# A change to a kernel

A Trainium2 kernel in raw Bass for eight cores. Each change is traced through the code before it is run; then its result is given, and at the end why.

## The inputs

From the reference program:

~~~python
kernel_name = 'mk_seq_postln_d1_jaxref_2048_a1f835'
~~~

The reference program's inputs, by name, type and shape, before any split over the cores:

~~~text
L0_attn_hidden_states: float32 [16, 2048, 2048]
L0_attn_Wq: float32 [2048, 2048]
L0_attn_bq: float32 [2048]
L0_attn_Wk: float32 [2048, 2048]
L0_attn_bk: float32 [2048]
L0_attn_Wv: float32 [2048, 2048]
L0_attn_bv: float32 [2048]
L0_attn_Wo: float32 [2048, 2048]
L0_attn_bo: float32 [2048]
L0_ffn_gate_up_packed: int32 [11264, 256]
L0_ffn_gate_up_scales: float16 [16, 11264]
L0_ffn_down_packed: int32 [2048, 704]
L0_ffn_down_scales: float16 [44, 2048]
~~~

## The kernel

This version passes the check below. Parts that the changes do not touch are left out, as marked.

~~~python
from contextlib import ExitStack
import numpy as np
import ml_dtypes
import concourse.bass as bass
import concourse.mybir as mybir
from concourse.bass_utils import run_bass_kernel_spmd
F32 = mybir.dt.float32
BF16 = mybir.dt.bfloat16
F16 = mybir.dt.float16
U16 = mybir.dt.uint16
AF = mybir.ActivationFunctionType
ALU = mybir.AluOpType
AX = mybir.AxisListType
D = 2048
NH = 16
HD = 128
SEQ = 2048
BATCH = 16
NCORES = 8
SPC = 2
TOK = SPC * SEQ
# ... lines 22 to 35 left out
TTOK = 512
NTT = TOK // TTOK
LN_EPS = 1e-5
RMS_EPS = 1e-6
# ... lines 40 to 53 stand in the diff
        return None
    return DQ_EARLY + k // 8, k % 8
def _segments(qt, c0, c1):
    marks = {c0, c1}
    for c in range(c0, c1, 512):
# ... lines 59 to 79 left out
def _pv_plan(g):
    kmin = max(0, 4 * g - 4)
    plan = [(16, 16 - kmin, 0, 512)]
    for l in range(4):
        if 4 * g + l >= 5:
            plan.append((0, l, 128 * l, 128 * l + 128))
    for kb in range(kmin, 15):
        q1 = 512 if g == 0 else min(512, 128 * (kb - kmin + 1))
# ... lines 88 to 93 stand in the diff
        return M.get(tag, 0)
    nc = bass.Bass("TRN2", target_bir_lowering=False)
    def din(name, shape, dtype):
        return nc.dram_tensor(name, shape, dtype, kind="ExternalInput")
    def scratch(name, shape, dtype):
        kind = "ExternalOutput" if name in dbg else "Internal"
        return nc.dram_tensor(name, shape, dtype, kind=kind)
# ... lines 101 to 115 left out
    y_out = nc.dram_tensor("y", [TOK, D], F32, kind="ExternalOutput")
    s_xb = scratch("s_xb", [TOK, D], BF16)
    s_at = scratch("s_at", [SPC, NH, 128, SEQ], BF16)
# ... lines 119 to 125 stand in the diff
            nc.sbuf_tensor("arena", [128, AR_BYTES // 2], BF16))
        ARENA_ADDR = nc.lookup_mloc(arena_h).addr
        ESZ = {F32: 4, U16: 2, BF16: 2, F16: 2}
        KB = 1024
        class Cur:
            def __init__(self, base):
                self.o = base
            def take(self, nbytes, align=64):
                self.o = (self.o + align - 1) // align * align
                r = self.o
                self.o += nbytes
                return r
        _tn = [0]
        def tile(cur, rows, cols, dtype):
            off = cur.take(cols * ESZ[dtype])
            _tn[0] += 1
            h = nc.alloc_sbuf_tensor_at(f"tl{_tn[0]}", [rows, cols], dtype,
                                        offset=ARENA_ADDR + off)
            return h[:, :]
        R0 = Cur(0)
        c_id16 = tile(R0, 128, 128, BF16)
# ... lines 147 to 163 left out
        RA = Cur(4 * KB)
        a_xt = [tile(RA, 128, 16 * 512, BF16) for _ in range(4)]
        a_w = [{w: tile(RA, 128, 2048, BF16) for w in "kqv"}
               for _ in range(2)]
        a_kt = [tile(RA, 128, 2048, BF16) for _ in range(2)]
        a_qt = [tile(RA, 128, 2048, BF16) for _ in range(2)]
        a_vt = tile(RA, 128, 2176, BF16)
        a_v = [tile(RA, 128, 2176, BF16) for _ in range(2)]
# ... lines 172 to 180 stand in the diff
        dq_s = tile(RA, 128, 1024, U16)
        dq_out = [tile(RA, 128, 4096, BF16) for _ in range(2)]
        assert RA.o <= AR_BYTES, RA.o
        RO = Cur(4 * KB)
        o_wo = tile(RO, 128, 16 * 2048, BF16)
# ... lines 186 to 192 stand in the diff
        o_bo = tile(ROX, 128, 2048, F32)
        assert ROX.o <= AR_BYTES, ROX.o
        RF = Cur(4 * KB)
        x1j_b = tile(RF, 128, 16 * 512, BF16)
        p3_h = tile(RF, 128, NIT * 512, BF16)
        RY = Cur(RF.o)
        dn_pk = [tile(RY, 128, 1024, U16) for _ in range(2)]
# ... lines 200 to 211 left out
        p3_x1j = [x1j_a, x1j_b]
        assert RF2.o <= 180 * KB, RF2.o
        RF3 = Cur(180 * KB)
        p3_x1r = tile(RF3, 128, 2048, F32)
        p3_sg = [tile(RF3, 128, 512, F32) for _ in range(2)]
        assert RF3.o <= 196 * KB, RF3.o
        psa = lambda n, s: ctx.enter_context(nc.psum_tensor(n, s, F32))
        ps_a = psa("ps_a", [128, 2048])
# ... lines 220 to 228 stand in the diff
                __slots__ = ("h", "n", "name")
            c = Ct()
            c.h = ctx.enter_context(nc.semaphore(name))
            c.n = 0
            c.name = name
            return c
        def mark(c, instr, tag=None, k=1):
            instr.then_inc(c.h, k)
            c.n += k
            if tag is not None:
                M2[tag] = c.n
            return c.n
        s_qkv = mksem("s_qkv")
        s_qev = mksem("s_qev")
        s_sc = mksem("s_sc")
        s_mx = mksem("s_mx")
# ... lines 245 to 250 stand in the diff
        s_bq = mksem("s_bq")
# ... lines 252 to 258 left out
        s_ox1 = mksem("s_ox1")
        s_t3 = mksem("s_t3")
        s_v3 = mksem("s_v3")
        s_c3 = mksem("s_c3")
# ... lines 263 to 274 stand in the diff
        d_gust = [mksem(f"d_gust{i}") for i in range(2)]
        d_dnst = [mksem(f"d_dnst{i}") for i in range(2)]
        d_wo = mksem("d_wo")
        d_bo = mksem("d_bo")
# ... lines 279 to 285 stand in the diff
        d_p3wd = [mksem(f"d_p3wd{i}") for i in range(3)]
        d_p3x1r = mksem("d_p3x1r")
        d_out = [mksem(f"d_out{i}") for i in range(4)]
        def droute(tag):
# ... lines 290 to 293 left out
            if f == "poolcst":
# ... lines 295 to 312 stand in the diff
                return d_pk[int(p[1]) % 2]
# ... lines 314 to 325 left out
            if f == "ox":
# ... lines 327 to 334 stand in the diff
                return d_p3wg[int(p[2]) % 2]
# ... lines 336 to 347 left out
        def dmark(instr, tag):
            return mark(droute(tag), instr, tag, 16)
        def dwait(e, tag):
            if tag in SPECIALS:
                for c, t in SPECIALS[tag]:
                    e.wait_ge(c.h, at(t))
            else:
# ... lines 355 to 362 stand in the diff
            for dst_t, src_t in ((c_eps1, eps1), (c_eps2, eps2), (c_neg1, neg1)):
                dmark(e.dma_start(out=dst_t, in_=src_t[:]), "cst")
# ... lines 365 to 415 stand in the diff
                if j == 0:
                    e.wait_ge(s_qkv.h, at(f"qkv:{12 * NHS - 1}"))
                elif j == 1:
                    e.wait_ge(s_sc.h, at(f"sc:{NGS - 1}"))
# ... lines 420 to 425 left out
            def load_ox(n):
# ... lines 427 to 430 left out
                dmark(e.dma_start(out=o_x[n % 2],
                                  in_=x_in[128 * n:128 * n + 128, :]),
                      f"ox:{n}")
            def store_x1(n):
# ... lines 435 to 442 stand in the diff
                    dwait(e, f"at:{NGRP - 1}")
                    dwait(e, f"at:{NGRP - 2}")
                elif tt == 1:
# ... lines 446 to 456 stand in the diff
                if usb >= 2:
                    e.wait_ge(s_t3.h, at(f"p3_gumm:{tt}:{usb - 2}"))
                elif tt >= 1:
                    e.wait_ge(s_t3.h, at(f"p3_gumm:{tt - 1}:{usb + 20}"))
                else:
                    e.wait_ge(s_pv.h, at(f"pv:{NGRP - 1}"))
# ... lines 463 to 476 left out
            def load_wd(tt, k):
                ob, q = divmod(k, 4)
                n = 16 * tt + k
                if n >= 3:
                    pt, pk = divmod(n - 3, 16)
                    e.wait_ge(s_t3.h, at(f"p3_dmm:{pt}:{pk}"))
                if tt == 0:
                    e.wait_ge(d_dnst[0].h, at(f"dn_q0:{ob}"))
# ... lines 485 to 492 stand in the diff
                    out=p3_wd[n % 3].rearrange("p (i c) -> p i c", c=512),
                    in_=src), f"p3_wd:{tt}:{k}")
            def load_x1r(n):
                if n >= 1:
                    e.wait_ge(s_v3.h, at(f"p3_r2:{n - 1}"))
                else:
                    e.wait_ge(s_or1.h, at(f"or1:{NTI - 1}"))
# ... lines 500 to 510 left out
            dmark(e.dma_start(out=o_bo,
                              in_=bo_in[0:1, :].to_broadcast([128, D])), "bo")
            load_ox(1)
            load_oat(0)
            load_oat(1)
# ... lines 516 to 521 stand in the diff
                if n == 8:
# ... lines 523 to 525 left out
            for tt in range(NTT):
# ... lines 527 to 532 stand in the diff
                        store_out(4 * tt - 4 + (usb - 3) // 2)
                    if usb == 12 and tt + 1 < NTT:
# ... lines 535 to 545 left out
        def _(e):
            dmark(e.dma_start(out=c_id16, in_=idm[:]), "poolcst")
            dmark(e.dma_start(out=c_tri, in_=m_tri[:]), "poolcst")
            dmark(e.dma_start(out=c_trisink, in_=m_trisink[:]), "poolcst")
            M2["poolcst"] = d_poolc.n
            def cast_x(k):
                r0 = SEQ + 64 * k
                dmark(e.dma_start(out=s_xb[r0:r0 + 64, :],
# ... lines 554 to 560 stand in the diff
            def load_w(hs, w, part):
                if hs >= 2:
                    e.wait_ge(s_qkv.h, at(f"qkv:{12 * (hs - 2) + 11}"))
                rows = slice(64 * part, 64 * part + 64)
                dmark(e.dma_start(out=a_w[hs % 2][w][rows],
                                  in_=w_h[w][hs % NH][rows]), f"w:{hs}:{w}")
# ... lines 567 to 591 left out
            def dn_load(n):
# ... lines 593 to 598 left out
                else:
                    e.wait_ge(s_omm.h, at(f"omm:{NTI - 1}"))
# ... lines 601 to 622 left out
            def den(gs):
                hs, qt = head_of(gs)
                two = len(_units(qt)) == 2
                e.wait_ge(s_ex.h, at(f"exq:{gs}"))
# ... lines 627 to 634 left out
            def load_wo(t):
                e.wait_ge(s_qkv.h, at(f"qkv:{12 * (NHS - 1) + 3 * t + 2}"))
# ... lines 637 to 695 left out
        def _(e):
            dwait(e, "poolcst")
            def qkv_mm(hs, step):
                j, dc = divmod(step, 16)
                t, wi = divmod(j, 3)
                idx = 12 * hs + j
                if t == 0 and dc == 0:
# ... lines 703 to 712 stand in the diff
                               a_w[hs % 2]["kqv"[wi]][:, 128 * dc:128 * dc + 128],
                               a_xt[t][:, 512 * dc:512 * dc + 512],
# ... lines 715 to 728 stand in the diff
                    e.wait_ge(s_qev.h, at(f"qev:{12 * hs + 10}"))
                q = a_qt[hs % 2][:, 128 * qt:128 * qt + 128]
                for (a, b, key, mask) in _segments(qt, c0, c1):
                    out = dst[:, a - c0:b - c0]
                    if mask is not None:
                        mt = {"tri": c_tri, "trisink": c_trisink}[mask]
                        e.matmul(out, c_id16, mt, start=True, stop=False)
                    ins = e.matmul(out, q,
                                   a_kt[hs % 2][:, key:key + b - a],
                                   start=(mask is None), stop=True)
                mark(s_sc, ins, f"su:{ui}")
                M2[f"sc:{gs}"] = s_sc.n
            def pv(grp, part):
# ... lines 742 to 755 stand in the diff
                    ins = e.matmul(dst[:, q0:q1],
                                   a_v[hs % 2][:, 128 * vb:128 * vb + 128],
                                   a_pt[grp % 2][:, 512 * slot + q0:
                                                 512 * slot + q1],
                                   start=(i == 0), stop=(i == len(plan) - 1),
                                   skip_group_check=True)
# ... lines 762 to 795 stand in the diff
                        c0 = 512 * h + 128 * (n % 4)
                        ins = e.matmul(
                            ps_o[n % 2][:, 512 * ob:512 * ob + 512],
                            at_t[:, c0:c0 + 128],
# ... lines 800 to 805 stand in the diff
                dwait(e, f"p3_x1j:{tt}")
                for usb in range(22):
                    par = usb % 2
                    dwait(e, f"p3_wg:{tt}:{usb}:1")
                    dwait(e, f"p3_wu:{tt}:{usb}:1")
                    for ol in range(2):
                        isl = 2 * usb + ol
                        gdst, udst = SETB[2 * ol], SETB[2 * ol + 1]
                        if isl >= 2:
                            e.wait_ge(s_v3.h, at(f"p3_h:{tt}:{isl - 2}"))
                        elif tt >= 1:
                            e.wait_ge(s_v3.h, at(f"p3_h:{tt - 1}:{isl + 42}"))
                        else:
                            e.wait_ge(s_or1.h, at(f"or1:{NTI - 1}"))
                        for kk in range(16):
                            cc, j = divmod(kk, 8)
                            ins = e.matmul(
# ... lines 823 to 828 left out
                        for kk in range(16):
                            cc, j = divmod(kk, 8)
                            ins = e.matmul(
# ... lines 832 to 834 left out
                                x1j[:, 512 * kk:512 * kk + 512],
# ... lines 836 to 841 stand in the diff
                    wd = p3_wd[(16 * tt + k) % 3]
                    dwait(e, f"p3_wd:{tt}:{k}")
                    for tc in range(4):
                        if k == 0 and tc == 0:
                            e.wait_ge(s_v3.h, at(f"p3_h:{tt}:43"))
                        if q == 0:
# ... lines 848 to 850 left out
                            elif tt >= 1:
                                e.wait_ge(s_c3.h,
# ... lines 853 to 858 stand in the diff
                                QUAR(tc),
# ... lines 860 to 870 left out
        def _(e):
# ... lines 872 to 874 left out
            def qkv_out(idx):
                hs, j = divmod(idx, 12)
                t, wi = divmod(j, 3)
                h = hs % NH
                src = ps_q[idx % 2]
                e.wait_ge(s_qkv.h, at(f"qkv:{idx}"))
                cols = slice(512 * t, 512 * t + 512)
                if wi == 0:
                    ins = e.activation(a_kt[hs % 2][:, cols], src, AF.Identity,
                                       bias=c_bias["k"][:, h:h + 1], scale=1.0)
                elif wi == 1:
                    ins = e.activation(a_qt[hs % 2][:, cols], src, AF.Identity,
                                       bias=c_bqs[:, h:h + 1], scale=QSCALE)
# ... lines 888 to 894 stand in the diff
                                     bias=c_bias["v"][:, h:h + 1], scale=1.0)
                    ins = e.activation(a_vt[:, 128 + 512 * t:640 + 512 * t],
                                       src, AF.Identity,
                                       bias=c_bias["v"][:, h:h + 1], scale=1.0)
                mark(s_qev, ins, f"qev:{idx}")
            def exps(gs, u):
                hs, qt = head_of(gs)
                c0, c1 = _units(qt)[u]
# ... lines 903 to 910 stand in the diff
                                 bias=stat(gs, NM1), scale=-1.0)
                mark(s_ex, e.activation(
                    a_p[gs % NP][:, p0 + c0:p0 + c1],
                    ps_s[ui % 2][:, 0:c1 - c0], AF.Exp,
                    bias=stat(gs, NM0 + u), scale=1.0,
                    accum_out=stat(gs, DEN0 + u)), f"ex:{ui}")
                M2[f"exq:{gs}"] = s_ex.n
            def pv_out(grp):
# ... lines 919 to 925 stand in the diff
                e.wait_ge(s_pvev.h, at(f"pvev:{grp}"))
# ... lines 927 to 953 stand in the diff
                e.drain()
# ... lines 955 to 970 stand in the diff
                e.drain()
                mark(s_c3, e.activation(st_rstd, st_rstd, AF.Exp,
# ... lines 973 to 985 left out
            for tt in range(NTT):
                for isl in range(NIT):
                    e.wait_ge(s_t3.h, at(f"p3_gmm:{tt}:{isl}"))
                    gsrc = SETB[2 * (isl % 2)]
                    if isl >= 2:
                        e.wait_ge(s_v3.h, at(f"p3_h:{tt}:{isl - 2}"))
                    elif tt >= 1:
                        e.wait_ge(s_v3.h, at(f"p3_h:{tt - 1}:{isl + 42}"))
                    else:
                        e.wait_ge(s_or1.h, at(f"or1:{NTI - 1}"))
# ... lines 996 to 1001 stand in the diff
                            tail_rms(n)
                        elif isl % 4 == 1:
                            tail_rstd(n)
                        elif isl % 4 == 2:
# ... lines 1006 to 1024 left out
        def _(e):
# ... lines 1026 to 1042 left out
            def dq_piece(n, i):
                par = n % 2
                jj, kind = divmod(i, 2)
# ... lines 1046 to 1054 left out
                ins = e.tensor_tensor(
# ... lines 1056 to 1063 left out
            def dn_piece(n, i):
                par = n % 2
                nf = 2 if n % NWB < 5 else 1
                jj, kind = divmod(i, 2)
# ... lines 1068 to 1076 left out
                if nf == 2:
                    dst = dn_out[par].rearrange(
                        "p (j f c) -> p j f c", j=4, f=2)[:, jj]
                else:
                    dst = dn_out[par].rearrange(
                        "p (j f c) -> p j f c", j=8, f=1)[:, jj]
                ins = e.tensor_tensor(
# ... lines 1084 to 1090 left out
            def maxes(gs, u):
                hs, qt = head_of(gs)
                c0, c1 = _units(qt)[u]
                ui = u_index[0]
                u_index[0] += 1
                e.wait_ge(s_sc.h, at(f"su:{ui}"))
                ins = e.tensor_reduce(stat(gs, NM0 + u),
                                      ps_s[ui % 2][:, 0:c1 - c0],
                                      axis=AX.X, op=ALU.max, negate=True)
                if u == 1:
                    e.drain()
                    ins = e.tensor_tensor(stat(gs, NM1), stat(gs, NM0),
                                          stat(gs, NM1), ALU.min)
                mark(s_mx, ins, f"mx:{ui}")
            def normalise(gs):
                hs, qt = head_of(gs)
                us = _units(qt)
                p0 = 128 if qt <= 4 else 124
                p = a_p[gs % NP]
                e.wait_ge(s_den.h, at(f"den:{gs}"))
                if len(us) == 2:
                    e.tensor_scalar(p[:, p0 + us[0][0]:p0 + us[0][1]],
                                    p[:, p0 + us[0][0]:p0 + us[0][1]],
                                    stat(gs, F0C), stat(gs, RDEN),
                                    ALU.mult, ALU.mult)
                a, b = us[-1]
# ... lines 1117 to 1137 stand in the diff
                if n >= 1:
                    e.wait_ge(s_ox1.h, at(f"ox1b:{n - 1}"))
                for q4 in range(4):
                    cols = slice(512 * q4, 512 * q4 + 512)
                    ins = e.tensor_tensor(o_r1[:, cols], ps_o[n % 2][:, cols],
# ... lines 1143 to 1151 left out
                mark(s_ovar, e.tensor_copy(st_var, st_ag[:, 1:2]), f"ovar:{n}")
                e.wait_ge(s_orstd.h, at(f"orstd:{n}"))
# ... lines 1154 to 1159 stand in the diff
                               y[:, 512 * q4:512 * q4 + 512])
# ... lines 1161 to 1188 left out
            for tt in range(NTT):
                for isl in range(NIT):
                    if tt >= 1 and isl < 16:
# ... lines 1192 to 1196 left out
                        elif isl % 4 == 2:
                            tail_nmr(n)
                    e.wait_ge(s_c3.h, at(f"p3_silu:{tt}:{isl}"))
                    e.wait_ge(s_t3.h, at(f"p3_umm:{tt}:{isl}"))
                    mark(s_v3, e.scalar_tensor_tensor(
# ... lines 1202 to 1207 stand in the diff
            for n in range(4 * NTT - 4, 4 * NTT):
# ... lines 1209 to 1247 left out
    gs = np.asarray(inputs["L0_ffn_gate_up_scales"])
# ... lines 1249 to 1271 left out
def _get_nc(dbg=()):
    key = tuple(sorted(dbg))
    if key not in _CACHED:
        _, M = build_program({}, dbg=dbg)
        nc, _ = build_program(M, dbg=dbg)
# ... lines 1277 to 1292 left out
~~~

## The check

Each version is built for the chip and then run in the instruction-level simulator with its race detector on. The run must end, and the outputs must be finite and agree with the reference within bounds. A version can fail by a data race, a semaphore race, a deadlock, NaN or inf, wrong values, a read of memory that it has not written, or a refusal by the build. The simulator fills memory that was never written with NaN and refuses most reads of bytes that still belong to an earlier tile. The race detector takes semaphore waits and drains, with what follows from them, as order. Queue order serves between TensorE's matmuls and transposes, except in the row-tile case below; on another engine it does not order a compute instruction's write after an earlier compute instruction's read, whatever the distance. It also counts as data races, when nothing orders them, two engines on one PSUM bank and 32-partition quadrant, reads included; two matmuls from different row tiles of one tiling mode into one bank and quadrant; and two Pool instructions in which different Q7 cores both read or both write the same 16 partitions, the cores being counted from each operand's start partition. A wait on an engine's compute instruction covers its earlier compute instructions. Most reads of SBUF or PSUM bytes last written under another tensor's name are refused, padding included.

## Change 1, to the kernel above

~~~diff
--- before.py
+++ after.py
@@ -40,14 +40,10 @@
 NHS = SPC * NH
 NGS = 16 * NHS
 NGRP = 4 * NHS
-NP = 5
+NP = 4
 NTI = TOK // 128
 def _units(qt):
-    width = 2048 if qt <= 4 else 4 + 128 * (20 - qt)
-    if width <= 1024:
-        return [(0, width)]
-    cut = 512 if width <= 1536 else 1024
-    return [(0, cut), (cut, width)]
+    return [(0, 2048 if qt <= 4 else 4 + 128 * (20 - qt))]
 def _dq_piece_of(gs):
     k = 8 * gs // DQ_SLOTS
     if 8 * (gs + 1) // DQ_SLOTS == k or DQ_EARLY + k // 8 >= NDQ:
@@ -88,6 +84,31 @@
         plan.append((1 + kb, 1 + kb - kmin, 0, q1))
     return plan
 PV_PLANS = [_pv_plan(g) for g in range(4)]
+def _p_span(qt):
+    return (1, 128, 16) if qt <= 4 else (qt % 4, 0, 21 - qt)
+def _turns(gs):
+    out = []
+    if 2 <= gs < NGS + 2:
+        out += [("p", gs - 2, j) for j in range(1 + (_p_span((gs - 2) % 16)[2] > 8))]
+    hs, qt = divmod(gs, 16)
+    if gs < NGS and qt < 3:
+        out.append(("v", hs, qt))
+    if hs == NH - 2 and qt >= 4:
+        out += [("x", qt - 4, j) for j in range(2)]
+    if hs == NH - 1 and qt < 4:
+        out += [("x", 12 + qt, j) for j in range(2)]
+    return out
+def _turn_numbers():
+    table = {}
+    for gs in range(NGS + 2):
+        for g in _turns(gs):
+            table[g] = len(table)
+    return table
+TURN = _turn_numbers()
+def _on_act(group):
+    kind, _, j = group
+    return kind == "v" or j == 0
+TURN_AT = {k: g for g, k in TURN.items()}
 def build_program(M, dbg=()):
     M2 = {}
     def at(tag):
@@ -119,7 +140,7 @@
     s_wgu = scratch("s_wgu", [2, NOB, 8, 128, 512], BF16)
     s_wdn = scratch("s_wdn", [NIT, 128, 2048], BF16)
     s_x1t = scratch("s_x1t", [TOK, D], F32)
-    s_x1b = scratch("s_x1b", [TOK, D], BF16)
+    s_x1f = scratch("s_x1f", [NTT, 128, 16, 512], BF16)
     with ExitStack() as ctx:
         AR_BYTES = 204 * 1024
         arena_h = ctx.enter_context(
@@ -172,9 +193,10 @@
         a_p = [tile(RA, 128, 2176, BF16) for _ in range(NP)]
         a_pt = [tile(RA, 128, 17 * 512, BF16) for _ in range(2)]
         a_at = [tile(RA, 128, 512, BF16) for _ in range(2)]
-        RX = Cur(RA.o - 2 * 1024 - 2 * 17 * 1024)
+        a_xh = [tile(RA, 128, 1024, BF16) for _ in range(2)]
+        RX = Cur(RA.o - 6 * 1024 - 2 * 17 * 1024)
         b_xb = [tile(RX, 128, 2048, BF16) for _ in range(8)]
-        assert RX.o <= RA.o - 2 * 1024
+        assert RX.o <= RA.o - 6 * 1024
         dq_pk = [tile(RA, 128, 1024, U16) for _ in range(2)]
         dq_sc = [tile(RA, 128, 512, F16) for _ in range(2)]
         dq_m = tile(RA, 128, 1024, U16)
@@ -186,7 +208,8 @@
         o_at = [tile(RO, 128, 16 * 512, BF16) for _ in range(2)]
         o_r1 = tile(RO, 128, 2048, F32)
         o_x1 = [tile(RO, 128, 2048, F32) for _ in range(2)]
-        o_x1b = [tile(RO, 128, 2048, BF16) for _ in range(2)]
+        o_x1b = tile(RO, 128, 2048, BF16)
+        o_xt = tile(RO, 128, 2048, BF16)
         assert RO.o <= 132 * KB, RO.o
         ROX = Cur(180 * KB)
         o_x = [tile(ROX, 128, 2048, F32) for _ in range(2)]
@@ -220,9 +243,13 @@
         ps_b = psa("ps_b", [128, 2048])
         QUAR = lambda i: ps_a[:, 512 * i:512 * i + 512]
         SETB = [ps_b[:, 512 * i:512 * i + 512] for i in range(4)]
-        ps_s = [ps_a[:, 0:1024], ps_a[:, 1024:2048]]
+        ps_s = [ps_a, ps_a]
         ps_q = [ps_b[:, 0:512], ps_b[:, 512:1024]]
-        ps_v = [ps_b[:, 1024:1536], ps_b[:, 1536:2048]]
+        ps_v = ps_b[:, 1024:1536]
+        ps_t = ps_b[:, 1536:2048].bitcast(BF16)
+        ps_x = [ps_a[:, 1024 * i:1024 * i + 1024].bitcast(BF16)
+                for i in range(2)]
+        ps_ot = [ps_a[:, 0:1024].bitcast(BF16), ps_b[:, 0:1024].bitcast(BF16)]
         ps_o = [ps_a, ps_b]
         def mksem(name):
             class Ct:
@@ -245,6 +272,14 @@
         s_ex = mksem("s_ex")
         s_den = mksem("s_den")
         s_nrm = mksem("s_nrm")
+        s_tp = mksem("s_tp")
+        s_tva = mksem("s_tva")
+        s_tvd = mksem("s_tvd")
+        s_xp = mksem("s_xp")
+        s_xe = mksem("s_xe")
+        s_ot = mksem("s_ot")
+        s_ota = mksem("s_ota")
+        s_otd = mksem("s_otd")
         s_pv = mksem("s_pv")
         s_pvev = mksem("s_pvev")
         s_zero = mksem("s_zero")
@@ -263,12 +298,9 @@
         d_cst = mksem("d_cst")
         d_poolc = mksem("d_poolc")
         d_xb = [mksem(f"d_xb{i}") for i in range(4)]
-        d_xt = [mksem(f"d_xt{i}") for i in range(4)]
+        d_xh = [mksem(f"d_xh{i}") for i in range(2)]
         d_x0 = [mksem(f"d_x0{i}") for i in range(8)]
-        d_xs = [mksem(f"d_xs{i}") for i in range(8)]
         d_w = [{w: mksem(f"d_w{w}{i}") for w in "kqv"} for i in range(2)]
-        d_v = [mksem(f"d_v{i}") for i in range(2)]
-        d_pt = [mksem(f"d_pt{i}") for i in range(NP)]
         d_at = [mksem(f"d_at{i}") for i in range(2)]
         d_pk = [mksem(f"d_pk{i}") for i in range(2)]
         d_psc = [mksem(f"d_psc{i}") for i in range(2)]
@@ -279,7 +311,7 @@
         d_oat = [mksem(f"d_oat{i}") for i in range(2)]
         d_ox = [mksem(f"d_ox{i}") for i in range(2)]
         d_x1t = [mksem(f"d_x1t{i}") for i in range(2)]
-        d_x1b = [mksem(f"d_x1b{i}") for i in range(2)]
+        d_x1f = mksem("d_x1f")
         d_p3x1j = [mksem(f"d_p3x1j{i}") for i in range(2)]
         d_p3wg = [mksem(f"d_p3wg{i}") for i in range(2)]
         d_p3wu = [mksem(f"d_p3wu{i}") for i in range(2)]
@@ -295,18 +327,12 @@
                 return d_poolc
             if f == "xb":
                 return d_xb[int(p[1]) % 4]
-            if f == "xt":
-                return d_xt[int(p[1]) % 4]
+            if f == "xh":
+                return d_xh[int(p[1]) % 2]
             if f == "w":
                 return d_w[int(p[1]) % 2][p[2]]
             if f == "x0":
                 return d_x0[int(p[1]) % 8]
-            if f == "xs":
-                return d_xs[int(p[1]) % 8]
-            if f == "v":
-                return d_v[int(p[1]) % 2]
-            if f == "pt":
-                return d_pt[int(p[1]) % NP]
             if f == "at":
                 return d_at[int(p[1]) % 2]
             if f in ("p0_pk", "dn_pk"):
@@ -327,8 +353,8 @@
                 return d_ox[int(p[1]) % 2]
             if f == "x1t":
                 return d_x1t[int(p[1]) % 2]
-            if f == "x1b":
-                return d_x1b[int(p[1]) % 2]
+            if f == "x1f":
+                return d_x1f
             if f == "p3_x1j":
                 return d_p3x1j[int(p[1]) % 2]
             if f == "p3_wg":
@@ -355,8 +381,35 @@
                 e.wait_ge(droute(tag).h, at(tag))
         def head_of(gs):
             return gs // 16, gs % 16
-        def pv_done(gs):
-            return (gs - 8) // 4
+        def wait_turned(e, k):
+            if _on_act(TURN_AT[k]):
+                e.wait_ge(s_tva.h, at(f"tv:{k}"))
+            else:
+                e.wait_ge(s_tvd.h, at(f"tv:{k}"))
+        def turn_dest(group):
+            kind, i, j = group
+            if kind == "p":
+                b0, _, nb = _p_span(i % 16)
+                n = min(8, nb - 8 * j)
+                return a_pt[i // 4 % 2].rearrange("p (b q) -> p b q", q=512)[
+                    :, b0 + 8 * j:b0 + 8 * j + n,
+                    128 * (i % 4):128 * (i % 4) + 128]
+            if kind == "v":
+                n = 8 if j < 2 else 1
+                return a_v[i % 2].rearrange("p (b c) -> p b c", c=128)[
+                    :, 8 * j:8 * j + n, :]
+            return a_xt[i // 4].rearrange("p (c t) -> p c t", c=16)[
+                :, 8 * j:8 * j + 8, 128 * (i % 4):128 * (i % 4) + 128]
+        def turn_source(group):
+            kind, i, j = group
+            if kind == "p":
+                n = min(8, _p_span(i % 16)[2] - 8 * j)
+            elif kind == "v":
+                n = 8 if j < 2 else 1
+            else:
+                n = 8
+            return ps_t[:, 0:128 * n].rearrange(
+                "p (b q) -> p b q", q=128)
         blk = ctx.enter_context(nc.Block())
         @blk.sync
         def _(e):
@@ -365,51 +418,19 @@
             for w in "kqv":
                 dmark(e.dma_start(out=c_bias[w], in_=b_in[w][:]), "cst")
             M2["cst"] = d_cst.n
-            def load_xt(s, t):
-                dwait(e, f"xb:{4 * s + t}")
-                e.wait_ge(s_qkv.h, at(f"qkv:{12 * (NH - 1) + 3 * t + 2}"))
-                t0 = SEQ * s + 512 * t
-                dmark(e.dma_start_transpose(
-                    out=a_xt[t].rearrange("p (c t) -> p c t", c=16),
-                    in_=s_xb[t0:t0 + 512, :]), f"xt:{4 * s + t}")
-            def turn_v(hs):
-                e.wait_ge(s_qev.h, at(f"qev:{12 * hs + 11}"))
-                if hs >= 2:
-                    e.wait_ge(s_pv.h, at(f"pv:{4 * (hs - 2) + 3}"))
-                dmark(e.dma_start_transpose(
-                    out=a_v[hs % 2].rearrange("p (b c) -> p b c", b=17),
-                    in_=a_vt), f"v:{hs}")
-            def turn_p(gs):
-                hs, qt = head_of(gs)
-                grp, l = divmod(gs, 4)
-                kmin = max(0, 4 * (grp % 4) - 4)
-                if l == 0 and grp >= 2:
-                    e.wait_ge(s_pv.h, at(f"pv:{grp - 2}"))
-                e.wait_ge(s_nrm.h, at(f"nrm:{gs}"))
-                if qt <= 4:
-                    b0, nb, src = 1, 16, a_p[gs % NP][:, 128:2176]
-                else:
-                    nb = 21 - qt
-                    b0, src = l, a_p[gs % NP][:, 0:128 * nb]
-                dst = a_pt[grp % 2].rearrange("p (b q) -> p b q", q=512)[
-                    :, b0:b0 + nb, 128 * l:128 * l + 128]
-                dmark(e.dma_start_transpose(out=dst, in_=src), f"pt:{gs}")
-            for i in range(16):
-                t, l = divmod(i, 4)
-                dwait(e, f"x0:{i}")
-                dmark(e.dma_start_transpose(
-                    out=a_xt[t].rearrange("p (c t) -> p c t", c=16)[
-                        :, :, 128 * l:128 * l + 128],
-                    in_=b_xb[i % 8]), f"xs:{i}")
-            for gs in range(NGS):
-                hs, qt = head_of(gs)
-                if qt == 0:
-                    turn_v(hs)
-                if hs == NH - 2 and qt in (5, 9, 13):
-                    load_xt(1, qt // 4 - 1)
-                if hs == NH - 1 and qt == 1:
-                    load_xt(1, 3)
-                turn_p(gs)
+            def load_xh(u):
+                i, half = divmod(u, 2)
+                if half == 0:
+                    dwait(e, f"xb:{4 + i // 4}")
+                if u >= 2:
+                    k = TURN["x", (u - 2) // 2, half]
+                    e.wait_ge(s_tp.h, at(f"tp:{k}"))
+                dmark(e.dma_start(
+                    out=a_xh[half],
+                    in_=s_xb[SEQ + 128 * i:SEQ + 128 * i + 128,
+                             1024 * half:1024 * half + 1024]), f"xh:{u}")
+            for u in range(32):
+                load_xh(u)
             def load_oat(j):
                 s, g = divmod(j, 4)
                 dwait(e, f"at:{4 * (16 * s + 15) + g}")
@@ -435,8 +456,14 @@
                 e.wait_ge(s_ox1.h, at(f"ox1b:{n}"))
                 dmark(e.dma_start(out=s_x1t[128 * n:128 * n + 128, :],
                                   in_=o_x1[n % 2]), f"x1t:{n}")
-                dmark(e.dma_start(out=s_x1b[128 * n:128 * n + 128, :],
-                                  in_=o_x1b[n % 2]), f"x1b:{n}")
+            def store_x1f(n):
+                e.wait_ge(s_ota.h, at(f"ota:{n}"))
+                e.wait_ge(s_otd.h, at(f"otd:{n}"))
+                tt, l = divmod(n, 4)
+                dmark(e.dma_start(
+                    out=s_x1f[tt, :, :, 128 * l:128 * l + 128],
+                    in_=o_xt.rearrange("p (c t) -> p c t", c=16)),
+                    f"x1f:{n}")
             def load_x1j(tt):
                 if tt == 0:
                     e.wait_ge(s_pv.h, at(f"pv:{NGRP - 1}"))
@@ -446,11 +473,10 @@
                     e.wait_ge(s_omm.h, at(f"omm:{NTI - 1}"))
                 else:
                     e.wait_ge(s_t3.h, at(f"p3_gudone:{tt - 2}"))
-                dwait(e, f"x1b:{4 * tt + 2}")
-                dwait(e, f"x1b:{4 * tt + 3}")
-                dmark(e.dma_start_transpose(
+                dwait(e, f"x1f:{4 * tt + 3}")
+                dmark(e.dma_start(
                     out=p3_x1j[tt % 2].rearrange("p (c t) -> p c t", c=16),
-                    in_=s_x1b[512 * tt:512 * tt + 512, :]), f"p3_x1j:{tt}")
+                    in_=s_x1f[tt]), f"p3_x1j:{tt}")
             def load_wgu(tt, usb):
                 gp, sbi = divmod(usb, 2)
                 par = usb % 2
@@ -485,8 +511,7 @@
                     e.wait_ge(d_dnst[1].h, at(f"dn_q1:{ob}"))
                     dwait(e, f"x1t:{NTI - 2}")
                     dwait(e, f"x1t:{NTI - 1}")
-                    dwait(e, f"x1b:{NTI - 2}")
-                    dwait(e, f"x1b:{NTI - 1}")
+                    dwait(e, f"x1f:{NTI - 1}")
                 src = s_wdn[11 * q:11 * q + 11, :,
                             512 * ob:512 * ob + 512].rearrange("t p c -> p t c")
                 dmark(e.dma_start(
@@ -516,6 +541,8 @@
             for n in range(NTI):
                 if n % 4 == 3 and n // 4 + 2 < 8:
                     load_oat(n // 4 + 2)
+                if n >= 1:
+                    store_x1f(n - 1)
                 store_x1(n)
                 if n + 2 < NTI:
                     load_ox(n + 2)
@@ -527,6 +554,8 @@
                 for usb in range(22):
                     if tt >= 1 or usb >= 2:
                         load_wgu(tt, usb)
+                    if tt == 0 and usb == 3:
+                        store_x1f(NTI - 1)
                     if tt >= 1 and usb in (1, 3, 5):
                         load_x1r(4 * tt - 4 + (usb + 1) // 2)
                     if tt >= 1 and usb in (3, 5, 7, 9):
@@ -554,7 +583,7 @@
                                   in_=x_in[r0:r0 + 64, :]), f"xb:{4 + k // 8}")
             def load_x0(i):
                 if i >= 8:
-                    dwait(e, f"xs:{i - 8}")
+                    e.wait_ge(s_xp.h, at(f"xp:{i - 8}"))
                 dmark(e.dma_start(out=b_xb[i % 8],
                                   in_=x_in[128 * i:128 * i + 128, :]),
                       f"x0:{i}")
@@ -703,10 +732,10 @@
                     dwait(e, f"w:{hs}:{'kqv'[wi]}")
                 if dc == 0:
                     if wi == 0 and hs == 0:
-                        for l in range(4):
-                            dwait(e, f"xs:{4 * t + l}")
+                        e.wait_ge(s_xe.h, at(f"xe:{4 * t + 3}"))
                     if wi == 0 and hs == NH:
-                        dwait(e, f"xt:{4 + t}")
+                        wait_turned(e, TURN["x", 4 * t + 3, 0])
+                        wait_turned(e, TURN["x", 4 * t + 3, 1])
                     if idx >= 2:
                         e.wait_ge(s_qev.h, at(f"qev:{idx - 2}"))
                 ins = e.matmul(ps_q[idx % 2],
@@ -715,14 +744,47 @@
                                start=(dc == 0), stop=(dc == 15))
                 if dc == 15:
                     mark(s_qkv, ins, f"qkv:{idx}")
+            def turn_x0(i):
+                dwait(e, f"x0:{i}")
+                if i >= 2:
+                    e.wait_ge(s_xe.h, at(f"xe:{i - 2}"))
+                for c in range(16):
+                    ins = e.matmul(ps_x[i % 2][:, 128 * c:128 * c + 128],
+                                   b_xb[i % 8][:, 128 * c:128 * c + 128],
+                                   c_id16, start=True, stop=True,
+                                   is_transpose=True, skip_group_check=True)
+                mark(s_xp, ins, f"xp:{i}")
+            def turn(group):
+                kind, i, j = group
+                k = TURN[group]
+                if k >= 1:
+                    wait_turned(e, k - 1)
+                if kind == "p":
+                    _, c0, nb = _p_span(i % 16)
+                    src, lo, n = a_p[i % NP], c0 + 1024 * j, min(8, nb - 8 * j)
+                    if j == 0:
+                        e.wait_ge(s_nrm.h, at(f"nrm:{i}"))
+                elif kind == "v":
+                    src, lo, n = a_vt, 1024 * j, 8 if j < 2 else 1
+                    if j == 0:
+                        e.wait_ge(s_qev.h, at(f"qev:{12 * i + 11}"))
+                else:
+                    src, lo, n = a_xh[j], 0, 8
+                    dwait(e, f"xh:{2 * i + j}")
+                for b in range(n):
+                    ins = e.matmul(ps_t[:, 128 * b:128 * b + 128],
+                                   src[:, lo + 128 * b:lo + 128 * b + 128],
+                                   c_id16, start=True, stop=True,
+                                   is_transpose=True, skip_group_check=True)
+                mark(s_tp, ins, f"tp:{k}")
             def scores(gs, u):
                 hs, qt = head_of(gs)
                 c0, c1 = _units(qt)[u]
                 ui = u_index[0]
                 u_index[0] += 1
                 dst = ps_s[ui % 2]
-                if ui >= 2:
-                    e.wait_ge(s_ex.h, at(f"ex:{ui - 2}"))
+                if ui >= 1:
+                    e.wait_ge(s_ex.h, at(f"ex:{ui - 1}"))
                 if qt == 0 and u == 0:
                     e.wait_ge(s_qev.h, at(f"qev:{12 * hs + 9}"))
                 if qt == 12 and u == 0:
@@ -742,14 +804,14 @@
                 hs, g = divmod(grp, 4)
                 plan = PV_PLANS[g]
                 half = (len(plan) + 1) // 2
-                dst = ps_v[grp % 2]
+                dst = ps_v
                 if part == 0:
                     if g == 0:
-                        dwait(e, f"v:{hs}")
-                    for l in range(4):
-                        dwait(e, f"pt:{4 * grp + l}")
-                    if grp >= 2:
-                        e.wait_ge(s_pvev.h, at(f"pvev:{grp - 2}"))
+                        wait_turned(e, TURN["v", hs, 2])
+                    wait_turned(e, TURN["p", 4 * grp + 3, 0])
+                    wait_turned(e, TURN["p", 4 * grp + (3 if g < 3 else 0), 1])
+                    if grp >= 1:
+                        e.wait_ge(s_pvev.h, at(f"pvev:{grp - 1}"))
                 lo, hi = (0, half) if part == 0 else (half, len(plan))
                 for i in range(lo, hi):
                     vb, slot, q0, q1 = plan[i]
@@ -762,34 +824,52 @@
                 if part == 1:
                     mark(s_pv, ins, f"pv:{grp}")
             u_index = [0]
-            for step in range(192):
-                qkv_mm(0, step)
+            for t in range(4):
+                for i in range(4 * t, 4 * t + 4):
+                    turn_x0(i)
+                for step in range(48 * t, 48 * t + 48):
+                    qkv_mm(0, step)
             for gs in range(NGS + 4):
                 hs, qt = head_of(gs)
                 if gs < NGS:
                     scores(gs, 0)
+                groups = _turns(gs)
+                for i in range(max(1, len(groups))):
+                    if groups:
+                        turn(groups[i])
                     if hs + 1 < NHS:
-                        for step in range(12 * qt, 12 * qt + 6):
-                            qkv_mm(hs + 1, step)
-                    if len(_units(qt)) == 2:
-                        scores(gs, 1)
-                    if hs + 1 < NHS:
-                        for step in range(12 * qt + 6, 12 * qt + 12):
+                        n = max(1, len(groups))
+                        for step in range(12 * qt + 12 * i // n,
+                                          12 * qt + 12 * (i + 1) // n):
                             qkv_mm(hs + 1, step)
                 if gs >= 6 and gs % 4 == 2:
                     pv((gs - 6) // 4, 0)
                 if gs >= 6 and gs % 4 == 3:
                     pv((gs - 7) // 4, 1)
+            def turn_x1(n, dst):
+                e.wait_ge(s_ox1.h, at(f"ox1b:{n}"))
+                if dst is ps_ot[0] and n == NTI - 1:
+                    e.wait_ge(s_ota.h, at(f"ota:{n - 1}"))
+                    e.wait_ge(s_otd.h, at(f"otd:{n - 1}"))
+                for c in range(16):
+                    ins = e.matmul(dst[:, 128 * c:128 * c + 128],
+                                   o_x1b[:, 128 * c:128 * c + 128],
+                                   c_id16, start=True, stop=True,
+                                   is_transpose=True, skip_group_check=True)
+                mark(s_ot, ins, f"ot:{n}")
             dwait(e, "wo")
             for n in range(NTI):
                 if n % 4 == 0:
                     dwait(e, f"oat:{n // 4}")
                 if n >= 2:
                     e.wait_ge(s_or1.h, at(f"or1:{n - 2}"))
+                    e.wait_ge(s_ota.h, at(f"ota:{n - 2}"))
+                    e.wait_ge(s_otd.h, at(f"otd:{n - 2}"))
                 elif n == 0:
                     e.wait_ge(s_ex.h, at(f"exq:{NGS - 1}"))
                 else:
                     e.wait_ge(s_pvev.h, at(f"pvev:{NGRP - 1}"))
+                    wait_turned(e, len(TURN) - 1)
                 at_t = o_at[(n // 4) % 2]
                 for h in range(NH):
                     for ob in range(4):
@@ -800,6 +880,8 @@
                             o_wo[:, 2048 * h + 512 * ob:
                                  2048 * h + 512 * ob + 512],
                             start=(h == 0), stop=(h == NH - 1))
+                    if h == 12 and n >= 1:
+                        turn_x1(n - 1, ps_ot[(n - 1) % 2])
                 mark(s_omm, ins, f"omm:{n}")
             for tt in range(NTT):
                 x1j = p3_x1j[tt % 2]
@@ -836,6 +918,8 @@
                                 start=(kk == 0), stop=(kk == 15))
                         mark(s_t3, ins, f"p3_umm:{tt}:{isl}", 1)
                     M2[f"p3_gumm:{tt}:{usb}"] = s_t3.n
+                    if tt == 0 and usb == 1:
+                        turn_x1(NTI - 1, ps_ot[0])
                 M2[f"p3_gudone:{tt}"] = s_t3.n
                 for k in range(16):
                     ob, q = divmod(k, 4)
@@ -853,6 +937,8 @@
                                           at(f"p3_yev:{tt - 1}:3:{tc}"))
                             else:
                                 e.wait_ge(s_or1.h, at(f"or1:{NTI - 2}"))
+                                e.wait_ge(s_ota.h, at(f"ota:{NTI - 1}"))
+                                e.wait_ge(s_otd.h, at(f"otd:{NTI - 1}"))
                         for i in range(11):
                             it = 11 * q + i
                             ins = e.matmul(
@@ -888,7 +974,8 @@
                 else:
                     if t == 0:
                         if hs >= 1:
-                            dwait(e, f"v:{hs - 1}")
+                            k = TURN["v", hs - 1, 2]
+                            e.wait_ge(s_tp.h, at(f"tp:{k}"))
                         else:
                             e.wait_ge(s_zero.h, at("zero"))
                         e.activation(a_vt[:, 124:128], src[:, 0:4], AF.Identity,
@@ -903,8 +990,9 @@
                 ui = u_index[0]
                 u_index[0] += 1
                 p0 = 128 if qt <= 4 else 124
-                if u == 0 and gs >= NP:
-                    dwait(e, f"pt:{gs - NP}")
+                if gs >= NP:
+                    k = TURN["p", gs - NP, int(_p_span((gs - NP) % 16)[2] > 8)]
+                    e.wait_ge(s_tp.h, at(f"tp:{k}"))
                 e.wait_ge(s_mx.h, at(f"mx:{ui}"))
                 if u == 1:
                     e.activation(stat(gs, F0C), stat(gs, NM0), AF.Exp,
@@ -919,7 +1007,7 @@
                 e.wait_ge(s_pv.h, at(f"pv:{grp}"))
                 if grp >= 2:
                     dwait(e, f"at:{grp - 2}")
-                mark(s_pvev, e.activation(a_at[grp % 2], ps_v[grp % 2],
+                mark(s_pvev, e.activation(a_at[grp % 2], ps_v,
                                           AF.Copy), f"pvev:{grp}")
             def at_store(grp):
                 hs, g = divmod(grp, 4)
@@ -927,27 +1015,56 @@
                 dmark(e.dma_start(
                     out=s_at[hs // NH, hs % NH][:, 512 * g:512 * g + 512],
                     in_=a_at[grp % 2]), f"at:{grp}")
+            def x0_out(i):
+                t, l = divmod(i, 4)
+                e.wait_ge(s_xp.h, at(f"xp:{i}"))
+                mark(s_xe, e.activation(
+                    a_xt[t].rearrange("p (c t) -> p c t", c=16)[
+                        :, :, 128 * l:128 * l + 128],
+                    ps_x[i % 2].rearrange("p (c t) -> p c t", c=16), AF.Copy),
+                    f"xe:{i}")
+            def turn_out(group):
+                kind, i, j = group
+                k = TURN[group]
+                e.wait_ge(s_tp.h, at(f"tp:{k}"))
+                if kind == "p" and j == 0 and i % 4 == 0 and i >= 8:
+                    e.wait_ge(s_pv.h, at(f"pv:{i // 4 - 2}"))
+                if kind == "v" and j == 0 and i >= 2:
+                    e.wait_ge(s_pv.h, at(f"pv:{4 * (i - 2) + 3}"))
+                mark(s_tva, e.activation(turn_dest(group), turn_source(group),
+                                         AF.Copy), f"tv:{k}")
             u_index = [0]
             e.wait_ge(s_zero.h, at("zero"))
-            for idx in range(12):
-                qkv_out(idx)
+            for t in range(4):
+                for i in range(4 * t, 4 * t + 4):
+                    x0_out(i)
+                for idx in range(3 * t, 3 * t + 3):
+                    qkv_out(idx)
             for gs in range(NGS + 6):
                 hs, qt = head_of(gs)
-                two = gs < NGS and len(_units(qt)) == 2
+                for group in _turns(gs):
+                    if group[0] == "p" and _on_act(group):
+                        turn_out(group)
                 if gs < NGS:
                     exps(gs, 0)
                 if gs >= 8 and gs % 4 == 0:
                     pv_out((gs - 8) // 4)
                 if gs >= 8 and gs % 4 == 1:
                     at_store((gs - 9) // 4)
-                for half in range(2):
-                    if half == 1 and two:
-                        exps(gs, 1)
-                    if gs < NGS and hs + 1 < NHS:
-                        lo = 12 * qt + 6 * half
-                        for j in range(12):
-                            if lo < 16 * (j + 1) <= lo + 6:
-                                qkv_out(12 * (hs + 1) + j)
+                for group in _turns(gs):
+                    if group[0] != "p" and _on_act(group):
+                        turn_out(group)
+                if gs < NGS and hs + 1 < NHS:
+                    for j in range(12):
+                        if 12 * qt < 16 * (j + 1) <= 12 * qt + 12:
+                            qkv_out(12 * (hs + 1) + j)
+            def x1_out(n):
+                src = ps_ot[n % 2] if n < NTI - 1 else ps_ot[0]
+                e.wait_ge(s_ot.h, at(f"ot:{n}"))
+                if n >= 1:
+                    dwait(e, f"x1f:{n - 1}")
+                mark(s_ota, e.activation(o_xt[:, 0:1024], src[:, 0:1024],
+                                         AF.Copy), f"ota:{n}")
             for n in range(NTI):
                 e.wait_ge(s_ovar.h, at(f"ovar:{n}"))
                 e.activation(st_rstd, st_var, AF.Ln, bias=c_eps1, scale=1.0)
@@ -955,16 +1072,19 @@
                 mark(s_orstd, e.activation(st_rstd, st_rstd, AF.Exp,
                                            scale=-0.5), f"orstd:{n}")
                 e.wait_ge(s_onmr.h, at(f"onmr:{n}"))
+                if n >= 1:
+                    e.wait_ge(s_ot.h, at(f"ot:{n - 1}"))
                 if n >= 2:
                     dwait(e, f"x1t:{n - 2}")
-                    dwait(e, f"x1b:{n - 2}")
                 e.activation(
-                    o_x1b[n % 2].rearrange("t (c j p) -> t c j p", c=2, j=8),
+                    o_x1b.rearrange("t (c j p) -> t c j p", c=2, j=8),
                     o_r1.rearrange("t (c p j) -> t c j p", c=2, j=8),
                     AF.Identity, bias=st_nmr, scale=st_rstd)
                 mark(s_ox1, e.activation(o_x1[n % 2], o_r1, AF.Identity,
                                          bias=st_nmr, scale=st_rstd),
                      f"ox1b:{n}")
+                if n < NTI - 1:
+                    x1_out(n)
             def tail_rms(n):
                 e.wait_ge(s_v3.h, at(f"p3_msq:{n}"))
                 e.activation(st_rstd, st_var, AF.Ln, bias=c_eps2, scale=1.0)
@@ -996,6 +1116,8 @@
                     mark(s_c3, e.activation(p3_sg[isl % 2], gsrc, AF.Silu,
                                         scale=WSC),
                          f"p3_silu:{tt}:{isl}", 1)
+                    if tt == 0 and isl == 3:
+                        x1_out(NTI - 1)
                     if tt >= 1 and isl < 16:
                         n = 4 * tt - 4 + isl // 4
                         if isl % 4 == 0:
@@ -1117,21 +1239,36 @@
                 mark(s_nrm, e.tensor_scalar(
                     p[:, p0 + a:p0 + b], p[:, p0 + a:p0 + b],
                     stat(gs, RDEN), None, ALU.mult), f"nrm:{gs}")
+            def turn_out(group):
+                kind, i, j = group
+                k = TURN[group]
+                e.wait_ge(s_tp.h, at(f"tp:{k}"))
+                if kind == "p" and i % 4 == 0 and i >= 8:
+                    e.wait_ge(s_pv.h, at(f"pv:{i // 4 - 2}"))
+                mark(s_tvd, e.tensor_copy(turn_dest(group), turn_source(group)),
+                     f"tv:{k}")
             u_index = [0]
             for n in range(DQ_EARLY):
                 for i in range(8):
                     dq_piece(n, i)
-            for gs in range(NGS):
-                hs, qt = head_of(gs)
-                maxes(gs, 0)
-                piece = _dq_piece_of(gs)
+            for gs in range(NGS + 2):
+                if gs < NGS:
+                    maxes(gs, 0)
+                if 1 <= gs <= NGS:
+                    normalise(gs - 1)
+                piece = _dq_piece_of(gs) if gs < NGS else None
                 if piece is not None:
                     dq_piece(*piece)
-                if len(_units(qt)) == 2:
-                    maxes(gs, 1)
-                if gs >= 1:
-                    normalise(gs - 1)
-            normalise(NGS - 1)
+                for group in _turns(gs):
+                    if not _on_act(group):
+                        turn_out(group)
+            def x1_out(n):
+                src = ps_ot[n % 2] if n < NTI - 1 else ps_ot[0]
+                e.wait_ge(s_ot.h, at(f"ot:{n}"))
+                if n >= 1:
+                    dwait(e, f"x1f:{n - 1}")
+                mark(s_otd, e.tensor_copy(o_xt[:, 1024:2048],
+                                          src[:, 1024:2048]), f"otd:{n}")
             for n in range(NTI):
                 e.wait_ge(s_omm.h, at(f"omm:{n}"))
                 e.wait_ge(s_xbo.h, at(f"xbo:{n}"))
@@ -1154,6 +1291,8 @@
                 mark(s_onmr, e.scalar_tensor_tensor(
                     st_nmr, st_ag[:, 0:1], -1.0, st_rstd,
                     ALU.mult, ALU.mult), f"onmr:{n}")
+                if n < NTI - 1:
+                    x1_out(n)
             def tail_stats(y):
                 for q4 in range(4):
                     e.bn_stats(st_bn[:, 6 * q4:6 * q4 + 6],
@@ -1202,6 +1341,8 @@
                         p3_h[:, 512 * isl:512 * isl + 512],
                         SETB[2 * (isl % 2) + 1], WSC, p3_sg[isl % 2],
                         ALU.mult, ALU.mult), f"p3_h:{tt}:{isl}", 1)
+                    if tt == 0 and isl == 3:
+                        x1_out(NTI - 1)
                     if tt == 0:
                         for k in range(5 * isl, min(5 * isl + 5, 8 * NDN)):
                             dn_piece(k // 8, k % 8)
~~~

### Trace

1. The diff in order.
- NP goes from 5 to 4, and `_units` returns one span of up to 2048 columns.
- `_p_span`, `_turns`, `TURN` and `_on_act` number the PE transposes.
- `s_x1b` becomes `s_x1f`; `a_xh` is added; RX moves.
- `o_x1b` becomes single and `o_xt` is new.
- PSUM: `ps_s` is all of ps_a. ps_b holds `ps_q` (banks 0-1), `ps_v` (bank 2) and `ps_t` (bank 3). `ps_x` and `ps_ot` are bf16 views.
- Semaphores `s_tp`, `s_tva`, `s_tvd`, `s_xp`, `s_xe`, `s_ot`, `s_ota`, `s_otd`, `d_xh` and `d_x1f` are new; `d_xt`, `d_xs`, `d_v`, `d_pt` and `d_x1b` go.
- Sync loses its transposing DMAs. PE gains `turn_x0`, `turn` and `turn_x1`. ACT and DVE gain the copies out.

2. Space, in KiB. RA runs 4, +64 a_xt = 68, +24 a_w = 92, +16 kt/qt = 108, +4.25 a_vt, +8.5 a_v = 120.75, +17 a_p = 137.75, +34 a_pt = 171.75, +2 a_at = 173.75, +4 a_xh = 177.75, +4 dq_pk, +2 dq_sc, +2 dq_m, +2 dq_s, +16 dq_out = 203.75. That is 208640 bytes against 208896. RX starts at 177.75-40 = 137.75, exactly a_pt, and takes 32 of its 34. RO is 4+64+32+8+16+4+4 = 132, at its limit.

3. First phase. `turn_x0(i)` writes 16 blocks of 256 bytes, each inside one bank. ps_x[0] is ps_a banks 0-1 and ps_x[1] is banks 2-3. For i=2 PE waits `xe:0`. ACT's `x0_out` waits `xp:i` and fills [128,16,128] from a source of that shape. `qkv_mm` at t waits `xe:4t+3`. Could scores(0) overwrite ps_x unread? It waits `qev:9`, which follows x0_out(15) on ACT. b_xb reloads wait `xp:i-8`.

4. Scores. Each writes all four banks of ps_a; `ex:{ui - 1}` holds the next. DVE's max precedes ACT's exp through `mx`, so no two engines share a bank. The widest span is p0=128, 2048 columns, ending at 2176. For qt=5 it is 124+1924 = 2048 = 128*16, matching nb=16.

5. `ps_t` is one bank, and every turn waits for turn k-1 on the semaphore of the engine that emptied it. Does the two-semaphore choice skip a reader? `_on_act` decides both the wait and the copying engine, so each link is exact and older ones follow through PE.

6. Deadlock at a middle gs=100. PE: scores(100) wants ex:99; turn p 98 j0 wants nrm:98, made in DVE pass 99. ACT pass 100 empties j0 before exps(100); DVE pass 100 empties j1 after maxes(100). Of the turns, DVE at pass 99 needs only those PE issued at 99. At hs=14, x j0 leaves on ACT after exps, whose max DVE does first. No cycle. At gs=NGS+1 the last p (qt 15, nb 6) has only j=0, on ACT.

7. `a_pt`. p i with i%4==0 waits `pv:i//4-2` on both engines. Does DVE have a j=1 for every such i? qt 0, 4, 8, 12 give nb 16, 16, 13, 9: yes. `pv` waits j=1 of 4*grp+3 for g<3 (nb 16, 14, 10) and of 4*grp for g=3 (nb 9; qt 13 has 8). All keys exist and each is the last DVE copy of its group.

8. `a_p` with four slots: exps(gs) waits the last tp of gs-4, issued at PE's gs-2. Its padding 0:124 stays from the zeroing, whose lines are left out. `a_vt`: the t=0 v output waits tp of ("v",hs-1,2), issued at qt=2, while that output comes at qt=3.

9. `a_xt` for the second sequence. x 0-3 come at hs 14, qt 4-7, after steps 0-47, the last readers of a_xt[0]; tp carries PE's earlier reads. x 4-7 follow step 95, x 8-11 step 143, x 12-15 step 191. qkv at hs=16 waits both halves of x 4t+3. `load_xh` reloads wait the matching tp. The Pool cast schedule behind `xb` is left out; the need at qt 4 is slightly earlier than before.

10. Projection phase. `turn_x1(n-1)` at h=12 writes the ps_o not being accumulated, after `ox1b:n-1`. ACT reads its first bank and DVE its second. PE n+1 waits `ota`/`otd` n-1. `o_x1b` is rewritten after `ot:n-1`, and `o_xt` after `x1f:n-1`, so `d_x1f` never has two stores in flight. Sync pass n issues store_x1f(n-1) before store_x1(n); ACT makes them in that order. At n=3, load_oat may wait on omm:3, but PE 3 needs only ox1b:2, whose needs sync passes 0 and 1 served.

11. Last tile, n=31. It goes to ps_ot[0] after usb 1; it waits ota/otd 30, while gate/up use ps_b. Down matmuls on ps_a wait ota/otd 31. Sync stores it at usb 3; load_wgu(0,3) needs gumm:0:1, counted before the turn. p3_wd waits `x1f:31`, which covers o_x1b and o_xt.

12. Legality. Transposes carry bf16 in, bf16 identity and bf16 PSUM out. The Trainium skill's PSUM page says a 2-byte transpose writes pairs into aligned words and never accumulates; counts here are 128 at unit step, so every pair is aligned. ACT and DVE only read narrow PSUM data, which that page allows.

13. Aliases. dq tiles shift down 256 bytes: dq_out[0] now ends at 195.75 and starts inside o_x[0] (180-188) by 0.25, and dq_out[1] touches o_x[1]. Does load_ox wait for both gust stores? Those lines are left out, so no guess is possible.

14. Weighing. No printed line fails. The riskiest new access is the shared `ps_t` bank, closed by `wait_turned(e, k - 1)`. Residual risk lies in the shifted dq alias and the cast timing, both unseen. The forecast is a pass.

Verdict before the run: it passes the check (chance of passing: 76 in 100).

### Result

The version passed the check. It also gave the right result on a Trainium2 chip.

## Why change 1 passed

A near version deadlocked:

~~~text
DeadlockException: Deadlock detected!
simulate(): machine quiescent with 5 timeline(s) still parked — deadlock:
  Core 0: PE waits for ACT, ACT waits for PE.
  Core 0: PE is stuck at I-14740 (EventSemaphore, just before kernel.py:775): s_tva (Sem108) is 278 and must be >= 279. ACT I-48930 (Activation, kernel.py:1034) would add 1, but comes 3 instructions after I-48927, where ACT is stuck; 345 more instructions would add to it.
  Core 0: ACT is stuck at I-48927 (EventSemaphore, just before kernel.py:983): s_qkv (Sem100) is 185 and must be >= 186. PE I-14752 (Matmult, kernel.py:741) would add 1, but comes 12 instructions after I-14740, where PE is stuck; 198 more instructions would add to it.
[cut]
~~~

From that version to this one:

~~~diff
--- before.py
+++ after.py
@@ -1052,11 +1052,11 @@
                 if gs >= 8 and gs % 4 == 1:
                     at_store((gs - 9) // 4)
+                for group in _turns(gs):
+                    if group[0] != "p" and _on_act(group):
+                        turn_out(group)
                 if gs < NGS and hs + 1 < NHS:
                     for j in range(12):
                         if 12 * qt < 16 * (j + 1) <= 12 * qt + 12:
                             qkv_out(12 * (hs + 1) + j)
-                for group in _turns(gs):
-                    if group[0] != "p" and _on_act(group):
-                        turn_out(group)
             def x1_out(n):
                 src = ps_ot[n % 2] if n < NTI - 1 else ps_ot[0]
~~~

The riskiest place is ACT's order at gs = 231 (hs 14, qt 7). There `_turns` gives four groups: p 229 j0, p 229 j1, x 3 j0 and x 3 j1. PE gives each group three steps of 84 to 95, so step 95, which marks `qkv:185`, follows the turn of x 3 j1.

That turn runs `wait_turned(e, k - 1)`, and k - 1 is x 3 j0, which ACT empties. ACT's range `12 * qt < 16 * (j + 1)` gives j = 5 there, so `qkv_out` waits for `qkv:185`.

The near version put the `group[0] != "p"` loop after `qkv_out`, so each engine waited for the other. The message fits. s_tva 279 counts 230 p, 45 v and 4 x copies; s_qkv 186 is idx 185; and I-14752, 12 after I-14740, fits one xh wait, eight transposes and steps 93 to 95.

With the copy first, its `tp` wait depends on no `qkv_out` of that pass. PE's steps there start no new `ps_q` group, and of the projection outputs one starting elsewhere needs only `qev:{idx - 2}`, from an earlier pass.

At qt 4 no projection ends; at qt 5 and 6 steps 63 and 79 precede the x j1 turn, so qt 7 is the first pass to bite. The deciding rule, in-order waits on both engines, comes from code and message.

The trace in hindsight. The forecast was right, but the decisive risk was not traced. Step 6 reached "No cycle" at hs 14 by comparing x j0 with `exps` alone; it never set the x copy against `qkv_out`, the order that separates pass from deadlock. Step 14 named the `ps_t` bank and its `wait_turned` line as a data hazard, missing that this wait is half of the possible cycle.

Step 10 says PE 3 "needs only ox1b:2"; it also waits for or1:1, ota:1 and otd:1, all earlier in that chain, so its conclusion stands. The sums of step 2 recount correctly. Step 4's "Each writes all four banks of ps_a" is false from qt 9 on, where a span of at most 1412 columns reaches only three banks or two; the `ex:{ui - 1}` wait holds for any width, so its conclusion stands.

Step 9's cast schedule, step 8's padding and step 13's dq overlap rested on left-out lines; the passing check and the right chip result found no fault there.

To carry over. When DMA transposes become PE transposes drained through one shared PSUM bank, place each drain copy against every other wait in the same pass of the draining engine, and run the pass where a matmul group ends after the last transpose.
